# A change to a kernel

A Trainium2 kernel in Tile for eight cores. Each change is traced through the code before it is run; then its result is given, and at the end why.

## The inputs

From the reference program:

~~~python
kernel_name = 'mk_audio_tower_d1_tok_audfeat1024_r4_910d22'
~~~

The reference program's inputs, by name, type and shape, before any split over the cores:

~~~text
x: bfloat16 [32, 250, 256]
L0_tok_ln_gamma: bfloat16 [512]
L0_tok_ln_beta: bfloat16 [512]
L0_tok_W: bfloat16 [256, 512]
L0_tok_b: bfloat16 [256]
L0_attn_W_q: bfloat16 [256, 256]
L0_attn_W_k: bfloat16 [256, 256]
L0_attn_W_v: bfloat16 [256, 256]
L0_attn_b_q: bfloat16 [256]
L0_attn_b_k: bfloat16 [256]
L0_attn_b_v: bfloat16 [256]
L0_ffn_shared_up: bfloat16 [1024, 256]
L0_ffn_shared_gate: bfloat16 [1024, 256]
L0_ffn_shared_down: bfloat16 [256, 1024]
L0_ffn_routed_up: bfloat16 [7, 1024, 256]
L0_ffn_routed_gate: bfloat16 [7, 1024, 256]
L0_ffn_routed_down: bfloat16 [7, 256, 1024]
L0_ffn_router_w: bfloat16 [7, 256]
~~~

## The kernel

This version passes the check below.

~~~python
from concourse import bass, mybir
from concourse.dve_ops import TENSOR_TENSOR_REDUCE
from concourse.libnrt import PhysicalAddress, get_dma_mask_from_physical, logical_to_physical_core_id
from concourse.masks import make_identity
F32 = mybir.dt.float32
BF = mybir.dt.bfloat16
F16 = mybir.dt.float16
I32 = mybir.dt.int32
ACT = mybir.ActivationFunctionType
ALU = mybir.AluOpType
AX = mybir.AxisListType
CORES = ("core_a", "core_b", "hbm")
NB, T, D, FI, E, DFF = 4, 125, 256, 512, 7, 1024
TOK = NB * T
SL = 2 * TOK
GROUP = [list(range(8))]
GROUPS = [[7], [0, 1], [2, 3, 4], [5, 6]]
def input_shard_spec():
    return {
        "x": (CORES, None, None),
        "L0_ffn_shared_gate": (CORES, None),
        "L0_ffn_shared_up": (CORES, None),
        "L0_ffn_shared_down": (None, CORES),
        "L0_ffn_routed_gate": (None, CORES, None),
        "L0_ffn_routed_up": (None, CORES, None),
        "L0_ffn_routed_down": (None, None, CORES),
    }
def two(ap):
    return ap.rearrange("p (j t) -> p j t", j=2)
def kernel(tc, ins, outs):
    nc = tc.nc
    with (
        tc.sbuf_pool(name="const", bufs=1) as cp,
        tc.sbuf_pool(name="work", bufs=2) as wp,
        tc.psum_pool(name="psum", bufs=1) as pp,
    ):
        k = Kernel(tc, nc, ins, outs[0], cp, wp, pp)
        with tc.manual_schedule(engines={nc.tensor.engine, nc.scalar.engine, nc.vector.engine, nc.gpsimd.engine}):
            with tc.sbuf_pool(name="early", bufs=1) as ep:
                k.front(ep)
            with tc.sbuf_pool(name="late", bufs=1, reuse_waits="tile") as lp:
                k.ffn(lp)
class Kernel:
    def __init__(self, tc, nc, ins, out, cp, wp, pp):
        self.tc, self.nc, self.ins, self.out = tc, nc, ins, out
        self.cp, self.wp, self.pp = cp, wp, pp
    def bank(self, shape, dt, tag="g"):
        return self.pp.tile(shape, dt, name=tag, tag=tag, bufs=4 if tag == "g" else 2)
    def front(self, ep):
        nc, ins, cp, wp, tc = self.nc, self.ins, self.cp, self.wp, self.tc
        zero = ep.tile([128, 512], BF, name="zero")
        nc.vector.memset(zero[:], 0.0)
        xt = ep.tile([T, NB, FI], BF, name="xt")
        wtok = ep.tile([128, 2, FI], BF, name="wtok")
        xin = [ins["x"][b].rearrange("(t r) c -> t (r c)", r=2) for b in range(NB)]
        nc.scalar.preload_act_table_set("natural_log_exp_and_others")
        nc.scalar.dma_start(out=xt[:, 1, :], in_=xin[1])
        nc.scalar.dma_start(out=wtok[:], in_=ins["L0_tok_W"].rearrange("(k p) f -> p k f", p=128))
        for b in (0, 2, 3):
            nc.sync.dma_start(out=xt[:, b, :], in_=xin[b])
        gb = cp.tile([8, 128], BF, name="gb")
        rows = cp.tile([16, 128], BF, name="rows")
        nc.gpsimd.dma_start(out=gb[0:4, :], in_=ins["L0_tok_ln_gamma"].rearrange("(c p) -> c p", p=128))
        nc.gpsimd.dma_start(out=gb[4:8, :], in_=ins["L0_tok_ln_beta"].rearrange("(c p) -> c p", p=128))
        ident = self.ident = cp.tile([128, 128], BF, name="ident")
        make_identity(nc, ident[:])
        eps = cp.tile([128, 1], F32, name="eps")
        nc.gpsimd.memset(eps[:], 1e-5)
        ones = cp.tile([1, 128], BF, name="ones")
        nc.gpsimd.memset(ones[:], 1.0)
        btok = cp.tile([1, D], BF, name="btok")
        nc.gpsimd.dma_start(out=btok[:], in_=ins["L0_tok_b"].rearrange("(o d) -> o d", o=1))
        nc.gpsimd.dma_start(out=rows[0:2, :], in_=ins["L0_attn_b_q"].rearrange("(c p) -> c p", p=128))
        nc.gpsimd.dma_start(out=rows[2:16, :], in_=ins["L0_ffn_router_w"].rearrange("e (c p) -> (e c) p", p=128))
        bv = cp.tile([T, D], BF, name="bv")
        nc.gpsimd.dma_start(out=bv[:], in_=ins["L0_attn_b_v"].rearrange("(o d) -> o d", o=1).broadcast_to([T, D]))
        wq = ep.tile([128, 2, D], BF, name="wq")
        wk = ep.tile([128, 2, D], BF, name="wk")
        wv = ep.tile([128, 2, D], BF, name="wv")
        gn = ep.tile([128, 8, D], BF, name="gn")
        un = ep.tile([128, 8, D], BF, name="un")
        dn = ep.tile([128, 2, 8, 128], BF, name="dn")
        nc.sync.dma_start(out=gn[:, 7, :], in_=ins["L0_ffn_shared_gate"][:, :])
        nc.sync.dma_start(out=un[:, 7, :], in_=ins["L0_ffn_shared_up"][:, :])
        nc.sync.dma_start(out=dn[:, :, 7, :], in_=ins["L0_ffn_shared_down"].rearrange("(k p) f -> p k f", p=128))
        nc.sync.dma_start(out=wq[:], in_=ins["L0_attn_W_q"].rearrange("(k p) f -> p k f", p=128))
        nc.sync.dma_start(out=wk[:], in_=ins["L0_attn_W_k"].rearrange("(k p) f -> p k f", p=128))
        nc.sync.dma_start(out=wv[:], in_=ins["L0_attn_W_v"].rearrange("(k p) f -> p k f", p=128))
        for a, b in ((0, 2), (2, 7)):
            nc.sync.dma_start(out=gn[:, a:b, :], in_=ins["L0_ffn_routed_gate"][a:b].rearrange("e p h -> p e h"))
            nc.sync.dma_start(out=un[:, a:b, :], in_=ins["L0_ffn_routed_up"][a:b].rearrange("e p h -> p e h"))
            for k in range(2):
                nc.sync.dma_start(out=dn[:, k, a:b, :], in_=ins["L0_ffn_routed_down"][a:b, k * 128:(k + 1) * 128, :].rearrange("e p f -> p e f"))
        mine = self.mine = [ep.tile([128, len(g), 768], BF, name=f"mine{i}") for i, g in enumerate(GROUPS)]
        full = self.full = [cp.tile([128, 8, len(g), 768], BF, name=f"full{i}") for i, g in enumerate(GROUPS)]
        self.w = {e: full[i][:, :, j, :] for i, g in enumerate(GROUPS) for j, e in enumerate(g)}
        self.nw = 0
        def warm(n, tag=None):
            junk = self.bank([128, 512], F32) if tag else self.pp.tile([128, 512], F32, name="junk", tag=f"acc{self.nw % 2}")
            self.nw += not tag
            for _ in range(n):
                nc.tensor.matmul(junk[:], zero[:, 0:128], zero[:], start=True, stop=True)
        halves = []
        def wtrans(e):
            i, j = next((i, g.index(e)) for i, g in enumerate(GROUPS) if e in g)
            p = self.pp.tile([128, 768], BF, name="wt", tag=f"acc{self.nw % 2}")
            self.nw += 1
            for k in range(2):
                nc.tensor.transpose(p[:, k * 128:(k + 1) * 128], gn[:, e, k * 128:(k + 1) * 128], ident[:])
            for k in range(2):
                nc.tensor.transpose(p[:, 256 + k * 128:256 + (k + 1) * 128], un[:, e, k * 128:(k + 1) * 128], ident[:])
            for k in range(2):
                nc.tensor.transpose(p[:, 512 + k * 128:512 + (k + 1) * 128], dn[:, k, e, :], ident[:])
            for h in range(2):
                halves.append(lambda copy, h=h: copy(mine[i][:, j, h * 384:(h + 1) * 384], p[:, h * 384:(h + 1) * 384]))
        def evac(n=1, copy=nc.scalar.copy):
            for _ in range(n):
                halves.pop(0)(copy)
        def stats(src, mv, j, name):
            st = wp.tile([T, 6], F32, name=name + "st")
            nc.vector.bn_stats(st[:], src)
            return lambda: nc.vector.bn_aggr(mv[:, j, :], st[:])
        def rsqrt(mv, name):
            n = mv.shape[1]
            r = wp.tile([T, n], F32, name=f"{name}rs{n}")
            nc.scalar.activation(r[:], mv[:, :, 1], ACT.Ln, bias=eps[0:T, :])
            nc.scalar.activation(r[:], r[:], ACT.Exp, scale=-0.5)
            return r
        def normalise(dst, src, mv, r, j):
            nc.vector.tensor_scalar(dst, src, mv[:, j, 0:1], r[:, j:j + 1], ALU.subtract, ALU.mult)
        h1 = self.h2 = cp.tile([T, NB, D], F32, name="h1")
        hnT = ep.tile([128, 2, TOK], BF, name="hnT")
        xn = [ep.tile([T, 2, FI], BF, name=f"xn{g}") for g in range(2)]
        hn = [x[:, :, 0:D] for x in xn]
        xnT = [ep.tile([128, 4, 2, T], BF, name=f"xnT{g}") for g in range(2)]
        mv1 = [wp.tile([T, 2, 2], F32, name=f"mv1{g}") for g in range(2)]
        mv2 = [wp.tile([T, 2, 2], F32, name=f"mv2{g}") for g in range(2)]
        mv3 = [wp.tile([T, 2, 2], F32, name=f"mv3{g}") for g in range(2)]
        wtT = ep.tile([128, 4, D], BF, name="wtT")
        wtg = ep.tile([128, 4, D], BF, name="wtg")
        colf = cp.tile([128, 4], F32, name="colf")
        colb = cp.tile([128, 4], BF, name="colb")
        brow = cp.tile([1, D], BF, name="brow")
        S = [slice(2 * g * T, (2 * g + 2) * T) for g in range(2)]
        B2 = [slice(2 * g, 2 * g + 2) for g in range(2)]
        def x_transpose(g, j):
            p = self.bank([128, 4, T + 1], BF)
            for c in range(4):
                nc.tensor.transpose(p[:, c, 0:T], xn[g][:, j, c * 128:(c + 1) * 128], ident[0:T, 0:T])
            return lambda: (nc.scalar.copy if j else nc.vector.tensor_copy)(xnT[g][:, :, j, :], p[:, :, 0:T])
        def project(g, j):
            q = self.bank([T, D], F32)
            for c in range(4):
                nc.tensor.matmul(q[:], xnT[g][:, c, j, :], wtg[:, c, :], start=(c == 0), stop=False)
            def finish():
                nc.tensor.matmul(q[:], ones[:, 0:T], brow[:], start=False, stop=True)
                nc.scalar.activation(h1[:, 2 * g + j, :], q[:], ACT.Relu)
            return finish
        def hn_transpose(g):
            p = self.bank([128, 2, 2, T + 1], BF)
            for c in range(2):
                for j in range(2):
                    nc.tensor.transpose(p[:, c, j, 0:T], hn[g][:, j, c * 128:(c + 1) * 128], ident[0:T, 0:T])
            nc.vector.tensor_copy(hnT[:, :, S[g]].rearrange("p c (j t) -> p c j t", j=2), p[:, :, :, 0:T])
        qT = ep.tile([128, 2, TOK], BF, name="qT")
        kT = ep.tile([128, 2, TOK], BF, name="kT")
        bqs = cp.tile([128, 2], BF, name="bqs")
        rwt = cp.tile([128, 14], BF, name="rwt")
        self.rw = rwt[:].rearrange("p (e c) -> p c e", c=2)
        vt = ep.tile([T, NB, D], BF, name="vt")
        pe = ep.tile([T, NB, T], BF, name="pe")
        peT = ep.tile([T, NB, T], BF, name="peT")
        nmax = cp.tile([T, NB], F32, name="nmax")
        rinv = cp.tile([T, NB], F32, name="rinv")
        onec = cp.tile([128, 1], BF, name="onec")
        nc.gpsimd.memset(onec[:], 1.0)
        hn3 = self.hn3 = cp.tile([T, NB, D], F16, name="hn3")
        hn3T = self.hn3T = cp.tile([128, 2, TOK], BF, name="hn3T")
        ident16 = self.ident16 = cp.tile([128, 128], F16, name="ident16")
        nc.gpsimd.tensor_copy(ident16[:], ident[:])
        def qk(g):
            pk = self.bank([128, 2, 2 * T], F32)
            pq = self.bank([128, 2, 2 * T], F32)
            for p, w in ((pk, wk), (pq, wq)):
                for m in range(2):
                    for k in range(2):
                        nc.tensor.matmul(p[:, m, :], w[:, k, m * 128:(m + 1) * 128], hnT[:, k, S[g]], start=(k == 0), stop=(k == 1))
            nc.scalar.copy(kT[:, :, S[g]], pk[:])
            return lambda: nc.vector.tensor_scalar(qT[:, :, S[g]], pq[:], 0.0625, None, ALU.mult)
        def values(g):
            p = self.bank([T, 2, D], F32, "m")
            for j in range(2):
                b = 2 * g + j
                for k in range(2):
                    nc.tensor.matmul(p[:, j, :], hnT[:, k, b * T:(b + 1) * T], wv[:, k, :], start=(k == 0), stop=(k == 1))
            return lambda: nc.scalar.copy(vt[:, B2[g], :], p[:])
        def scores(g):
            sp = self.bank([T, 2, T], F32)
            for j in range(2):
                b = 2 * g + j
                kb = slice(b * T, (b + 1) * T)
                for k in range(2):
                    nc.tensor.matmul(sp[:, j, :], bqs[:, k:k + 1].broadcast_to([128, T]), kT[:, k, kb], start=(k == 0), stop=False)
                for k in range(2):
                    nc.tensor.matmul(sp[:, j, :], qT[:, k, kb], kT[:, k, kb], start=False, stop=(k == 1))
            return sp
        def rowmax(g, sp):
            nc.vector.tensor_reduce(nmax[:, B2[g]], sp[:], axis=AX.X, op=ALU.max, negate=True)
            for j in range(2):
                b = 2 * g + j
                nc.scalar.activation(pe[:, b, :], sp[:, j, :], ACT.Exp, bias=nmax[:, b:b + 1])
        def probs(g):
            p = self.bank([T, 2, T + 1], BF)
            for j in range(2):
                nc.tensor.transpose(p[:, j, 0:T], pe[:, 2 * g + j, :], ident[0:T, 0:T])
            nc.vector.tensor_copy(peT[:, B2[g], :], p[:, :, 0:T])
        def attend(g):
            z = self.bank([T, 2], F32, "m")
            p = self.bank([T, 2, D], F32)
            for j in range(2):
                nc.tensor.matmul(z[:, j:j + 1], peT[:, 2 * g + j, :], onec[0:T, :], start=True, stop=True)
            for j in range(2):
                b = 2 * g + j
                nc.tensor.matmul(p[:, j, :], peT[:, b, :], vt[:, b, :], start=True, stop=True)
            def add(j):
                b = 2 * g + j
                nc.vector.scalar_tensor_tensor(h1[:, b, :], p[:, j, :], rinv[:, b:b + 1], h1[:, b, :], ALU.mult, ALU.add)
            return lambda: nc.vector.reciprocal(rinv[:, B2[g]], z[:]), add
        def stats3(g):
            fs = [stats(h1[:, 2 * g + j, :], mv3[g], j, "c") for j in range(2)]
            for f in fs:
                f()
            return rsqrt(mv3[g], "c")
        def ln3(g, r):
            for j in range(2):
                b = 2 * g + j
                normalise(hn3[:, b, :], h1[:, b, :], mv3[g], r, j)
        def hn3_transpose(g):
            p = self.bank([128, 2, 2, T + 1], F16)
            for j in range(2):
                for c in range(2):
                    nc.tensor.transpose(p[:, c, j, 0:T], hn3[:, 2 * g + j, c * 128:(c + 1) * 128], ident16[0:T, 0:T])
            (nc.vector.tensor_copy if g else nc.scalar.copy)(hn3T[:, :, S[g]].rearrange("p c (j t) -> p c j t", j=2), p[:, :, :, 0:T])
        gather = tc.collective(replica_groups=GROUP, shared_outs=[f[:] for f in full], sems=len(GROUPS))
        cc = gather.__enter__()
        def send(i):
            cc.remote_dma_broadcast_einops(full[i][:], mine[i][:], remote_sem=cc.sems[i], repeat="R p e f -> S p R e f")
        warm(7)
        rp = self.bank([128, 8], BF, "m")
        nc.tensor.transpose(rp[:], gb[:], ident[0:8, 0:8])
        warm(1)
        def norm1(b, r):
            normalise(xn[b // 2][:, b % 2, :], xt[:, b, :], mv1[b // 2], r, b % 2)
        def stats1(b):
            return stats(xt[:, b, :], mv1[b // 2], b % 2, "a")
        def stats2(b):
            return stats(h1[:, b, :], mv2[b // 2], b % 2, "b")
        def scaled(c):
            nc.scalar.activation(wtg[:, c, :], pw[c // 2][:, c % 2, :], ACT.Copy, scale=colf[:, c:c + 1])
        a0 = stats1(0)
        a1 = stats1(1)
        a0()
        a1()
        r = rsqrt(mv1[0], "a")
        nc.vector.tensor_copy(colf[:], rp[:, 0:4])
        a0 = stats1(2)
        pw = []
        for h in range(2):
            p = self.pp.tile([128, 2, D], BF, name="pw", tag=f"acc{self.nw % 2}")
            self.nw += 1
            for c in range(2):
                for k in range(2):
                    nc.tensor.transpose(p[:, c, k * 128:(k + 1) * 128], wtok[:, k, (2 * h + c) * 128:(2 * h + c + 1) * 128], ident[:])
            pw.append(p)
        norm1(0, r)
        norm1(1, r)
        t0 = x_transpose(0, 0)
        t1 = x_transpose(0, 1)
        warm(3, "g")
        a1 = stats1(3)
        for c in range(4):
            scaled(c)
        t0()
        a0()
        a1()
        t1()
        r = rsqrt(mv1[1], "a")
        nc.vector.tensor_copy(colb[:], rp[:, 4:8])
        for h in range(2):
            nc.vector.tensor_copy(wtT[:, 2 * h:2 * h + 2, :], pw[h][:])
        q0 = project(0, 0)
        q1 = project(0, 1)
        bp = self.bank([1, D], F32, "m")
        nc.tensor.matmul(bp[:], ones[:, 0:1], btok[:], start=True, stop=False)
        for c in range(4):
            nc.tensor.matmul(bp[:], colb[:, c:c + 1], wtT[:, c, :], start=False, stop=(c == 3))
        nc.scalar.copy(brow[:], bp[:])
        norm1(2, r)
        norm1(3, r)
        t2 = x_transpose(1, 0)
        q0()
        q1()
        t3 = x_transpose(1, 1)
        t2()
        t3()
        a0 = stats2(0)
        a1 = stats2(1)
        a0()
        a1()
        r = rsqrt(mv2[0], "b")
        q2 = project(1, 0)
        q2()
        q3 = project(1, 1)
        q3()
        wtrans(7)
        warm(1, "g")
        for j in range(2):
            normalise(hn[0][:, j, :], h1[:, j, :], mv2[0], r, j)
        a0 = stats2(2)
        rp = self.bank([128, 16], BF, "m")
        nc.tensor.transpose(rp[:], rows[:], ident[0:16, 0:16])
        hn_transpose(0)
        evac(2)
        send(0)
        a1 = stats2(3)
        a0()
        a1()
        nc.vector.tensor_scalar(bqs[:], rp[:, 0:2], 0.0625, None, ALU.mult)
        nc.vector.tensor_copy(rwt[:], rp[:, 2:16])
        r = rsqrt(mv2[1], "b")
        for j in range(2):
            normalise(hn[1][:, j, :], h1[:, 2 + j, :], mv2[1], r, j)
        q0 = qk(0)
        q0()
        v0 = values(0)
        hn_transpose(1)
        v0()
        wtrans(0)
        wtrans(1)
        evac(1)
        for b in range(NB):
            nc.gpsimd.tensor_add(h1[:, b, :], h1[:, b, :], bv[:])
        self.constants()
        sp0 = scores(0)
        rowmax(0, sp0)
        q1 = qk(1)
        q1()
        v1 = values(1)
        v1()
        evac(1)
        probs(0)
        sp1 = scores(1)
        rowmax(1, sp1)
        evac(2)
        send(1)
        recip, add = attend(0)
        wtrans(2)
        recip()
        add(0)
        probs(1)
        add(1)
        recip, add = attend(1)
        wtrans(3)
        evac(2)
        recip()
        r0 = stats3(0)
        add(0)
        add(1)
        wtrans(4)
        warm(3, "g")
        evac(1)
        r1 = stats3(1)
        evac(1)
        ln3(0, r0)
        hn3_transpose(0)
        wtrans(5)
        ln3(1, r1)
        evac(2)
        nc.scalar.preload_act_table_set("silu_and_others")
        hn3_transpose(1)
        self.router()
        wtrans(6)
        evac(4, nc.vector.tensor_copy)
        send(2)
        send(3)
        for i in range(len(GROUPS)):
            cc.wait_inc(cc.sems[i], 16, acquire=[full[i][:]])
        gather.__exit__(None, None, None)
    def router(self):
        nc, cp = self.nc, self.cp
        lp = self.bank([T, NB, E], F32, "m")
        for b in range(NB):
            for k in range(2):
                nc.tensor.matmul(lp[:, b, :], self.hn3T[:, k, b * T:(b + 1) * T], self.rw[:, k, :], start=(k == 0), stop=(k == 1))
        iot = cp.tile([T, 2, NB, E], F32, name="iot")
        nc.gpsimd.iota(iot[:], pattern=[[0, 2], [0, NB], [1, E]], base=0, channel_multiplier=0, allow_small_or_imprecise_dtypes=True)
        lg = cp.tile([T, NB, 8], F32, name="lg")
        nc.gpsimd.memset(lg[:, :, E:], -3.0e38)
        nc.vector.tensor_copy(lg[:, :, 0:E], lp[:])
        mx = cp.tile([T, NB, 8], F32, name="mx")
        ix = cp.tile([T, NB, 8], mybir.dt.uint32, name="ix")
        for b in range(NB):
            nc.vector.max(mx[:, b, :], lg[:, b, :])
        for b in range(NB):
            nc.vector.max_index(ix[:, b, :], mx[:, b, :], lg[:, b, :])
        top = ix[:, :, 0:2].rearrange("p b i -> p i b").unsqueeze(3).broadcast_to([T, 2, NB, E])
        oh = self.oh = cp.tile([T, 2, NB, E], F32, name="oh")
        lt = cp.tile([T, 2, NB, E], F32, name="lt")
        mk = self.mk = cp.tile([T, NB, E], BF, name="mk")
        cm = self.cm = cp.tile([T, NB, E], BF, name="cm")
        nc.vector.tensor_tensor(oh[:], iot[:], top, ALU.is_equal)
        nc.vector.tensor_tensor(lt[:], iot[:], top, ALU.is_gt)
        nc.vector.tensor_tensor(mk[:], oh[:, 0], oh[:, 1], ALU.add)
        nc.vector.tensor_tensor(cm[:], lt[:, 0], lt[:, 1], ALU.add)
        ld = self.ld = cp.tile([T, NB, E], F32, name="ld")
        nc.vector.tensor_tensor(ld[:], lg[:, :, 0:E], mx[:, :, 0:1].broadcast_to([T, NB, E]), ALU.subtract)
        self.th = cp.tile([T, NB, E], F32, name="th")
    def slots_pe(self):
        nc = self.nc
        mk, cm = self.mk, self.cm
        sl = self.sl = self.bank([T, NB, E], F32, "m")
        nc.tensor.matmul(sl[:], self.upper[0:T, 0:T], mk[:], start=True, stop=False)
        for b in range(3):
            nc.tensor.matmul(sl[:, b + 1:, :], self.allone[0:T, 0:T], mk[:, b:b + 1, :].broadcast_to([T, 3 - b, E]), start=False, stop=False, skip_group_check=True)
        for b in range(NB):
            nc.tensor.matmul(sl[:], self.allone[0:T, 0:T], cm[:, b:b + 1, :].broadcast_to([T, NB, E]), start=False, stop=(b == 3))
        cn = self.cn = self.bank([T, 2, E], F32, "m")
        for i, src in enumerate((mk, cm)):
            for b in range(NB):
                nc.tensor.matmul(cn[:, i, :], self.allone[0:T, 0:T], src[:, b, :], start=(b == 0), stop=(b == 3))
    def constants(self):
        nc, cp = self.nc, self.cp
        allone = self.allone = cp.tile([128, 128], BF, name="allone")
        nc.gpsimd.memset(allone[:], 1.0)
        upper = self.upper = cp.tile([128, 128], BF, name="upper")
        nc.gpsimd.affine_select(upper[:], allone[:], pattern=[[1, 128]], compare_op=ALU.is_gt, fill=0.0, base=0, channel_multiplier=-1)
        slots16 = self.slots16 = cp.tile([T, SL], F16, name="slots16")
        nc.gpsimd.iota(slots16[:], pattern=[[1, SL]], base=0, channel_multiplier=0, allow_small_or_imprecise_dtypes=True)
        slotid = self.slotid = cp.tile([T, 8], F32, name="slotid")
        nc.gpsimd.iota(slotid[:], pattern=[[T, 8]], base=0, channel_multiplier=1, allow_small_or_imprecise_dtypes=True)
        xg = self.xg = cp.tile([128, 2, SL + TOK], BF, name="xg")
        nc.gpsimd.memset(xg[:, :, SL:], 0.0)
        yt = self.yt = [cp.tile([128, 2, TOK], BF, name=f"yt{i}") for i in range(2)]
        for t in yt:
            nc.gpsimd.memset(t[:], 0.0)
    def ffn(self, lp):
        tc, nc, cp, wp, pp = self.tc, self.nc, self.cp, self.wp, self.pp
        slots16, slotid, xg, yt = self.slots16, self.slotid, self.xg, self.yt
        acc = [pp.tile([T, 2, D], F32, name=f"acc{g}", tag=f"acc{g}") for g in range(2)]
        P = cp.tile([T, NB, SL], F16, name="P")
        s12 = cp.tile([T, 2, NB], F32, name="s12")
        cnt = cp.tile([1, 2, 8], I32, name="cnt")
        rng = cp.tile([T, 2, E], F32, name="rng")
        hbufs = [cp.tile([128, 8, TOK], BF, name="hs0"), lp.tile([128, 8, TOK], BF, name="hs1")]
        def slots_dve():
            nc.vector.memset(cnt[:], 1)
            tmp = cp.tile([T, 2, NB, E], F32, name="tmp")
            nc.vector.tensor_tensor(tmp[:], self.oh[:], self.sl[:].unsqueeze(1).broadcast_to([T, 2, NB, E]), ALU.mult)
            nc.vector.reduce_sum(s12[:], tmp[:], axis=AX.X)
            nc.vector.tensor_scalar(cnt[:, 0, 0:E], self.cn[0:1, 0, :], 1.0, None, ALU.max)
            nc.vector.tensor_copy(cnt[:, 1, 0:E], self.cn[0:1, 1, :])
            nc.vector.tensor_copy(rng[:, 0, :], self.cn[:, 1, :])
            nc.vector.tensor_tensor(rng[:, 1, :], self.cn[:, 0, :], rng[:, 0, :], ALU.add)
        pq = [wp.tile([T, TOK], F16, name=f"pq{i}", bufs=1) for i in range(2)]
        def build_p(h, b):
            c = slice(h * TOK, (h + 1) * TOK)
            q = pq[b % 2]
            nc.vector.tensor_scalar(q[:], slots16[:, c], s12[:, 0, b:b + 1], None, ALU.is_equal)
            nc.vector.tensor_scalar(P[:, b, c], slots16[:, c], s12[:, 1, b:b + 1], None, ALU.is_equal)
            if b % 2:
                for x in (b - 1, b):
                    nc.vector.tensor_tensor(P[:, x, c], P[:, x, c], pq[x % 2][:], ALU.add)
        def dispatch(h):
            for d in range(2):
                p = next_bank([128, TOK], F32) if h else self.bank([128, TOK], F32, "m")
                for b in range(NB):
                    nc.tensor.matmul(p[:], self.hn3[:, b, d * 128:(d + 1) * 128], P[:, b, h * TOK:(h + 1) * TOK], start=(b == 0), stop=(b == 3))
                nc.scalar.copy(xg[:, d, h * TOK:(h + 1) * TOK], p[:])
        ring = []
        def next_bank(shape, dt):
            ring.append(0)
            i = (len(ring) + 1) % 6
            return self.bank(shape, dt) if len(ring) <= 10 or i < 4 or self.last else pp.tile(shape, dt, name="ga", tag=f"acc{i - 4}")
        self.last = False
        w = self.w[7]
        hs = hbufs[0]
        def sgate(r):
            g = self.bank([128, TOK], F32)
            u = self.bank([128, TOK], F32)
            for k in range(2):
                nc.tensor.matmul(g[:], w[:, r, k * 128:(k + 1) * 128], self.hn3T[:, k, :], start=(k == 0), stop=(k == 1))
            for k in range(2):
                nc.tensor.matmul(u[:], w[:, r, 256 + k * 128:256 + (k + 1) * 128], self.hn3T[:, k, :], start=(k == 0), stop=(k == 1))
            s = wp.tile([128, TOK], BF, name="s")
            v = wp.tile([128, TOK], BF, name="v")
            nc.scalar.activation(s[:], g[:], ACT.Silu)
            nc.scalar.copy(v[:], u[:])
            nc.vector.tensor_tensor(hs[:, r, :], s[:], v[:], ALU.mult)
        def sdown(r):
            for b in range(NB):
                nc.tensor.matmul(acc[b // 2][:, b % 2, :], hs[:, r, b * T:(b + 1) * T], w[:, r, 512:768],
                                 start=(r == 0 and b % 2 == 0), stop=(r == 7), skip_group_check=True)
        why = "counts and offsets of a 500-token top-2 dispatch, clamped to at least 1 when written"
        def load_regs(eng, row, lo, hi):
            return nc.values_load_multi_w_load_instructions(
                cnt[0:1, row, :], engines=[eng.engine], min_val=lo, max_val=hi, skip_runtime_bounds_check_because=why)[1]
        def widths(eng):
            ns = load_regs(eng, 0, 1, TOK)
            for i in range(0, 8, 4):
                eng.move_shape([eng.shape_register(e) for e in range(i, i + 4)], [[(1, ns[e]), (1, 1), (1, 1), (1, 1)] for e in range(i, i + 4)])
        xes, hss, ms = {}, {}, {}
        def fetch(e):
            xes[e] = wp.tile([128, 2, TOK], BF, name="xe")
            if e == 0:
                nc.vector.tensor_copy(xes[e][:], xg[:, :, 0:TOK])
            else:
                nc.gpsimd.tensor_copy(xes[e][:], xg[:, :, bass.ds(offp[e], TOK)])
        pieces = [(h, b) for h in range(2) for b in range(NB)]
        for r in range(8):
            if r == 7:
                build_p(*pieces.pop(0))
                fetch(0)
                build_p(*pieces.pop(0))
            sgate(r)
            if r == 0:
                nc.scalar.activation(self.th[:], self.ld[:], ACT.Tanh, scale=0.5)
            if r == 1:
                self.slots_pe()
                slots_dve()
            if 1 <= r < 7:
                build_p(*pieces.pop(0))
            if r == 3:
                widths(nc.tensor)
            if r == 4:
                widths(nc.scalar)
            if r == 5:
                widths(nc.vector)
                offv = load_regs(nc.vector, 1, 0, SL)
                offp = load_regs(nc.gpsimd, 1, 0, SL)
            if r == 6:
                dispatch(0)
            if r >= 2:
                sdown(r - 2)
        def dyn(eng, e, ap):
            return ap.shape_from_register(eng.shape_register(e))
        iw = cp.tile([T, 2, 2 * (T + E)], F16, name="iw")
        for q in range(2):
            for c in (0, T + 2 * E):
                nc.gpsimd.tensor_copy(iw[:, q, c:c + T], self.ident16[0:T, 0:T])
        W = iw[:, :, T:T + 2 * E].rearrange("t q (j e) -> t q j e", j=2)
        ws = cp.tile([T, 8], F32, name="ws")
        em = cp.tile([T, 8, E], F32, name="em")
        sw = cp.tile([T, 8, 2, E], F32, name="sw")
        def weight_ops():
            v = nc.vector
            ex = cp.tile([T, NB, E], F32, name="ex")
            den = cp.tile([T, NB, E], F32, name="den")
            zs = cp.tile([T, NB], F32, name="zs")
            ts = cp.tile([T, NB], F32, name="ts")
            em2 = cp.tile([T, 8, E], F32, name="em2")
            sid = slotid[:].unsqueeze(2).broadcast_to([T, 8, E])
            return [
                lambda: v.tensor_scalar(den[:], self.th[:], -1.0, 1.0, ALU.mult, ALU.add),
                lambda: v.reciprocal(den[:], den[:]),
                lambda: v.scalar_tensor_tensor(ex[:], self.th[:], 1.0, den[:], ALU.add, ALU.mult),
                lambda: v.reduce_sum(zs[:], ex[:], axis=AX.X),
                lambda: v.tensor_tensor(ex[:], ex[:], self.mk[:], ALU.mult),
                lambda: v.reduce_sum(ts[:], ex[:], axis=AX.X),
                lambda: v.scalar_tensor_tensor(ts[:], zs[:], 1e-9, ts[:], ALU.mult, ALU.add),
                lambda: v.reciprocal(ts[:], ts[:]),
                lambda: v.tensor_tensor(W, ex[:].rearrange("t (q j) e -> t q j e", j=2), ts[:].rearrange("t (q j) -> t q j", j=2).unsqueeze(3).broadcast_to([T, 2, 2, E]), ALU.mult),
                lambda: v.tensor_tensor(em[:], sid, rng[:, 0:1, :].broadcast_to([T, 8, E]), ALU.is_ge),
                lambda: v.tensor_tensor(em2[:], sid, rng[:, 1:2, :].broadcast_to([T, 8, E]), ALU.is_lt),
                lambda: v.tensor_tensor(em[:], em[:], em2[:], ALU.mult),
            ]
        later = []
        def then(n, op):
            later.append([n, op])
        def run_later():
            for x in [x for x in later if x[0] == 0]:
                x[1]()
            later[:] = [[n - 1, op] for n, op in later if n]
        def block(s):
            for q in range(2):
                p = next_bank([T, 2 * (T + E)], F32)
                for j in range(2):
                    c = slice(j * T, j * T + T + E)
                    ci = slice(j * (T + E), (j + 1) * (T + E))
                    nc.tensor.matmul(p[:, c], P[:, 2 * q + j, s * T:(s + 1) * T], iw[:, q, ci], start=(j == 0), stop=(j == 1), skip_group_check=True)
                def out(p=p, q=q):
                    src = p[:].rearrange("t (j c) -> t j c", j=2)[:, :, 0:T]
                    dst = cs[:, s, 2 * q * T:(2 * q + 2) * T].rearrange("t (j c) -> t j c", j=2)
                    (nc.vector.tensor_copy if q else nc.scalar.copy)(dst, src)
                    nc.vector.tensor_tensor(sw[:, s, q, :], p[:, T:T + E], em[:, s, :], ALU.mult)
                then(0, out)
            if s == 7:
                then(2, lambda: nc.vector.reduce_sum(ws[:], sw[:].rearrange("t s q e -> t s (q e)"), axis=AX.X))
        ya = lp.tile([128, 2, SL + TOK], BF, name="ya")
        ys = lp.tile([T, 8, D], BF, name="ys")
        cs = lp.tile([T, 8, TOK], BF, name="cs")
        def rgate(e, r):
            pe = lambda ap: dyn(nc.tensor, e, ap)
            w, x = self.w[e], xes[e]
            if r == 0:
                hss[e] = hbufs[(e + 1) % 2]
            g = next_bank([128, TOK], F32)
            u = next_bank([128, TOK], F32)
            for k in range(2):
                nc.tensor.matmul(pe(g[:]), w[:, r, k * 128:(k + 1) * 128], pe(x[:, k, :]), start=(k == 0), stop=(k == 1))
            for k in range(2):
                nc.tensor.matmul(pe(u[:]), w[:, r, 256 + k * 128:256 + (k + 1) * 128], pe(x[:, k, :]), start=(k == 0), stop=(k == 1))
            s = wp.tile([128, TOK], BF, name="s")
            nc.scalar.activation(dyn(nc.scalar, e, s[:]), dyn(nc.scalar, e, g[:]), ACT.Silu)
            dv = lambda ap: dyn(nc.vector, e, ap)
            nc.vector.custom_op(TENSOR_TENSOR_REDUCE, out=dv(hss[e][:, r, :]), in0=dv(u[:]), in1=dv(s[:]), s0=0.0, s1=1.0)
        def rdown(e, r):
            pe = lambda ap: dyn(nc.tensor, e, ap)
            w = self.w[e]
            if r == 0:
                ms[e] = [self.bank([128, TOK], F32, "m") for c in range(2)]
            for c in range(2):
                nc.tensor.matmul(pe(ms[e][c][:]), w[:, r, 512 + c * 128:512 + (c + 1) * 128], pe(hss[e][:, r, :]), start=(r == 0), stop=(r == 7))
            if r == 7:
                y = yt[e % 2]
                for c in range(2):
                    if c and e == E - 1:
                        nc.vector.tensor_copy(dyn(nc.vector, e, y[:, c, :]), dyn(nc.vector, e, ms[e][c][:]))
                    else:
                        nc.scalar.activation(dyn(nc.scalar, e, y[:, c, :]), dyn(nc.scalar, e, ms[e][c][:]), ACT.Copy)
                if e >= E - 2:
                    then(0, lambda: nc.vector.tensor_copy(ya[:, :, bass.ds(offv[e], TOK)], y[:]))
                else:
                    nc.gpsimd.tensor_copy(ya[:, :, bass.ds(offp[e], TOK)], y[:])
        def slots_major(s):
            p = self.bank([T, D], BF)
            for c in range(2):
                nc.tensor.transpose(p[:, c * 128:(c + 1) * 128], ya[:, c, s * T:(s + 1) * T], self.ident[:])
            if s % 2:
                nc.vector.tensor_scalar(ys[:, s, :], p[:], ws[:, s:s + 1], None, ALU.mult)
            else:
                nc.scalar.activation(ys[:, s, :], p[:], ACT.Copy, scale=ws[:, s:s + 1])
        sums = []
        def add_block(b, s):
            if not sums:
                sums.extend(pp.tile([T, 2, D], F32, name=f"sum{g}", tag=f"acc{g}") for g in range(2))
            nc.tensor.matmul(sums[b // 2][:, b % 2, :], cs[:, s, b * T:(b + 1) * T], ys[:, s, :], start=(s == 0 and b % 2 == 0), stop=(s == 7), skip_group_check=True)
        def add_blocks(lo, hi):
            for s in range(lo, hi):
                for b in range(NB):
                    add_block(b, s)
        pending = []
        sh = lp.tile([T, NB, D], F32, name="sh")
        fin = [lp.tile([T, D], BF, name=f"fin{b}") for b in range(NB)]
        allf = [lp.tile([T, 7, D], BF, name=f"allf{b}") for b in range(NB)]
        wops = weight_ops()
        when = [(2, 5), (3, 4), (3, 6), (4, 4), (4, 6), (5, 3), (5, 5), (5, 7)]
        sdown(6)
        for e in range(E):
            self.last = e == E - 1
            for r in range(8):
                rgate(e, r)
                run_later()
                if (e, r) == (0, 0):
                    sdown(7)
                if e == 0 and r < 2:
                    g = slice(2 * r, 2 * r + 2)
                    nc.scalar.copy(sh[:, g, :], acc[r][:])
                    nc.gpsimd.tensor_tensor(self.h2[:, g, :], sh[:, g, :], self.h2[:, g, :], ALU.add)
                if (e, r) == (0, 2):
                    dispatch(1)
                if (e, r) == (0, 5):
                    fetch(1)
                if r == 0 and 1 <= e < E - 1:
                    fetch(e + 1)
                if wops and e:
                    wops.pop(0)()
                if (e, r) in when:
                    block(when.index((e, r)))
                if e == 6 and r >= 5:
                    slots_major(r - 5)
                    if r == 7:
                        slots_major(3)
                pending.append((e, r))
                while len(pending) > (4 if pending[0][1] == 0 else 3):
                    rdown(*pending.pop(0))
        for x in pending:
            rdown(*x)
        run_later()
        add_blocks(0, 2)
        for s in range(4, 8):
            slots_major(s)
        for b in (0, 2):
            for s in (2, 3):
                add_block(b, s)
        for b in (0, 2, 1, 3):
            for s in range(2 if b % 2 else 4, 8):
                add_block(b, s)
            nc.vector.tensor_tensor(fin[b][:], sums[b // 2][:, b % 2, :], self.h2[:, b, :], ALU.add)
        self.deliver(fin, allf)
    def deliver(self, fin, allf):
        tc, nc = self.tc, self.nc
        o = self.out.rearrange("(r b) t d -> b t r d", b=NB)
        order = (0, 2, 1, 3)
        with tc.collective(replica_groups=GROUP, shared_outs=[a[:] for a in allf], sems=NB) as cc:
            for arm in tc.SwitchCoreId([nc.gpsimd.engine, nc.sync.engine], n=256):
                rank = arm.logical % 8
                chip = arm.logical - rank
                phys = [logical_to_physical_core_id(chip + r, arm.node_id_4, trn_type="TRN2") for r in range(8)]
                masks = [get_dma_mask_from_physical(p, phys[0]) for p in phys]
                assert phys[rank] == arm.pa.phys
                to = PhysicalAddress.from_phys(phys[0])
                if rank:
                    for b in order:
                        cc.remote_dma(allf[b][:, rank - 1, :], fin[b][:], remote_sem=cc.sems[b], pid=to.pnc, routing_id=to.rid, dma_engine_mask=masks[rank])
                else:
                    inc = sum(m.bit_count() for m in masks[1:])
                    cc.wait_entry_barrier(synchronizes=[a[:] for a in allf])
                    for b in order:
                        nc.sync.dma_start(out=o[b][:, 0], in_=fin[b][:])
                    for b in order:
                        cc.wait_inc(cc.sems[b], inc, acquire=[allf[b][:]])
                    for b in order:
                        nc.sync.dma_start(out=o[b][:, 1:], in_=allf[b][:])
~~~

## The check

Each version is built for the chip and then run in the instruction-level simulator with its race detector on. The run must end, and the outputs must be finite and agree with the reference within bounds. A version can fail by a data race, a semaphore race, a deadlock, NaN or inf, wrong values, a read of memory that it has not written, or a refusal by the build. The simulator fills memory that was never written with NaN and refuses most reads of bytes that still belong to an earlier tile. Tile gives a tile its slot at its first write; tiles of one tag take their slots in the order in which the code first writes them, while other ready work may be reordered; a deadlock over slots is found when the kernel is built.

## Change 1, to the kernel above

~~~diff
--- before.py
+++ after.py
@@ -587,12 +587,10 @@
                     c = slice(j * T, j * T + T + E)
                     ci = slice(j * (T + E), (j + 1) * (T + E))
                     nc.tensor.matmul(p[:, c], P[:, 2 * q + j, s * T:(s + 1) * T], iw[:, q, ci], start=(j == 0), stop=(j == 1), skip_group_check=True)
-                def out(p=p, q=q):
-                    src = p[:].rearrange("t (j c) -> t j c", j=2)[:, :, 0:T]
-                    dst = cs[:, s, 2 * q * T:(2 * q + 2) * T].rearrange("t (j c) -> t j c", j=2)
-                    (nc.vector.tensor_copy if q else nc.scalar.copy)(dst, src)
-                    nc.vector.tensor_tensor(sw[:, s, q, :], p[:, T:T + E], em[:, s, :], ALU.mult)
-                then(0, out)
+                src = p[:].rearrange("t (j c) -> t j c", j=2)[:, :, 0:T]
+                dst = cs[:, s, 2 * q * T:(2 * q + 2) * T].rearrange("t (j c) -> t j c", j=2)
+                then(q, lambda dst=dst, src=src: nc.scalar.copy(dst, src))
+                then(1 - q, lambda p=p, q=q: nc.vector.tensor_tensor(sw[:, s, q, :], p[:, T:T + E], em[:, s, :], ALU.mult))
             if s == 7:
                 then(2, lambda: nc.vector.reduce_sum(ws[:], sw[:].rearrange("t s q e -> t s (q e)"), axis=AX.X))
         ya = lp.tile([128, 2, SL + TOK], BF, name="ya")
~~~

### Trace

1. The diff, in order.
- The closure `out` in `block` goes. It ran copy then multiply for each `q`, all at delay 0.
- `src` (PSUM `p`, columns 0:T of each half) and `dst` (`cs[:, s, ...]`, BF) are now computed at call time. The copy is always `nc.scalar.copy`, at delay `q`.
- The multiply `sw[:, s, q, :] = p[:, T:T+E] * em[:, s, :]` is queued at delay `1 - q`.
- Touched: `next_bank` tiles (tag `g`, 4 slots; `acc0`/`acc1`, 1 slot each), `cs`, `sw`, `later`.

2. Do the lambdas capture the right values? `dst`, `src`, `p` and `q` are default arguments. `s` is the parameter of one `block` call, so later calls do not alter it. The first lambda takes two defaults, and `x[1]()` passes nothing. This closes.

3. Is the scalar copy legal? ScalarE reads PSUM F32 at any element-aligned address and writes BF to SBUF. The shape is `[T, 2, T]` on both sides, and q=0 already used this form. The multiply stays on VectorE with one PSUM input, `p`; `em` is SBUF. Both are legal.

4. Delays: `rgate` and then `run_later` come before `block` in each trip. Block 0 at (2,5): (2,6) runs copy q0 and multiply q1; (2,7) runs multiply q0 and copy q1. Middle, block 4 at (4,6): (4,7) and (5,0). Last, block 7 at (5,7): (6,0) and (6,1), with the reduce at delay 2, so (6,2). All 16 slices of `sw` are written before `reduce_sum` reads them. `slots_major(0)` first reads `ws` at (6,5). `cs` is first read in `add_blocks(0, 2)`, after the loop. No unwritten read.

5. Are `em` and `W` ready? Twelve `wops` are popped one per trip from (1,0), ending at (2,3), before block 0 at (2,5). This closes.

6. Can a bank be requested again before its delayed reader is issued? Let a block take calls n, n+1. The next trip takes n+2, n+3 and issues the delay-0 reads. The following trip takes n+4, n+5 and then issues the delay-1 reads. Call n+6 is the first reuse in the ring of six. If a block follows in that trip, as (3,4) to (3,6), its calls n+6, n+7 come after `run_later`. Thus even the `acc` tags with one slot have their readers ahead of the reuse. The steady state closes.

7. `self.last` breaks the six-ring at e=6. Calls through block 7: 48 rgates × 2 = 96, `dispatch(1)` 2, eight blocks 16, total 114. Block 7 holds 113 and 114: i = 114%6 = 0 and 115%6 = 1, both tag `g`. (6,0) takes 115, 116, i = 2, 3, both `g`. (6,1) takes 117, 118; i = 4, 5 would be `acc`, but `self.last` forces `g`. Tiles 113 and 114 still each have a reader issued only after `rgate(6, 1)`.
Is that a cycle? Under strict rotation it would be: matmul 117 would wait for multiply q0, which follows the VectorE op of (6,1), which needs matmul 118. But the allocator takes slots from a free pool at first write. Tiles 115 and 116 have all their readers (Silu and `TENSOR_TENSOR_REDUCE`) issued in (6,0), and those depend on nothing in (6,1). Their two slots come free and serve 117 and 118, while 113 and 114 keep theirs. Tensor waits a little, and the delayed reads follow. From (6,2) all four slots circulate. No cycle under a free pool, though the margin is zero.

8. Other readers of `g`: `slots_major` starts at (6,5), after the delayed reads. The `sums` tiles on `acc0`/`acc1` come after the loop; block 7 is not on those tags. No new conflict.

9. PSUM bank conflict: ScalarE and VectorE both read each `p`, now in different trips. Tile orders two engines on one bank, and the old q=0 path also had both engines. Queue order: q1 copies after Silu of the same trip, and no Tensor work before them depends on them apart from slot release. This closes.

10. Values: the same products and copies, with only the engine of the q=1 copy changed. Both round F32 to BF within bounds.

11. The riskiest access is the delayed read of 113/114 across (6,1). It closes on the (6,0) tiles, whose readers are already issued and which free two `g` slots. A slot deadlock at build is the remaining risk, should slots rotate strictly. The forecast is a pass.

Verdict before the run: it passes the check (chance of passing: 62 in 100).

### Result

The version passed the check.

## Why change 1 passed

A near version deadlocked:

~~~text
concourse.bass_interp.DeadlockException: Deadlock detected!
Tile xe_1377 (needed by I-1378, InstTensorCopy from kernel.py::517) is waiting for a slot of tag 'xe' (without tag= or offset=, a tile's tag is its name) of pool 'work' (bufs=2); all of that tag's slots are held by xe_1154, xe_1263.
Tile ga_1348 (needed by I-1349, InstMatmult from kernel.py::589) is waiting for a slot of tag 'acc1' of pool 'psum' (bufs=1); all of that tag's slots are held by ga_1313.
If the tiles on a line above must be live at the same time, raise bufs= for their tag or give some of them another tag.
[cut]
~~~

From that version to this one:

~~~diff
--- before.py
+++ after.py
@@ -591,7 +591,7 @@
                 dst = cs[:, s, 2 * q * T:(2 * q + 2) * T].rearrange("t (j c) -> t j c", j=2)
                 then(q, lambda dst=dst, src=src: nc.scalar.copy(dst, src))
-                then(q + 1, lambda p=p, q=q: nc.vector.tensor_tensor(sw[:, s, q, :], p[:, T:T + E], em[:, s, :], ALU.mult))
+                then(1 - q, lambda p=p, q=q: nc.vector.tensor_tensor(sw[:, s, q, :], p[:, T:T + E], em[:, s, :], ALU.mult))
             if s == 7:
-                then(3, lambda: nc.vector.reduce_sum(ws[:], sw[:].rearrange("t s q e -> t s (q e)"), axis=AX.X))
+                then(2, lambda: nc.vector.reduce_sum(ws[:], sw[:].rearrange("t s q e -> t s (q e)"), axis=AX.X))
         ya = lp.tile([128, 2, SL + TOK], BF, name="ya")
         ys = lp.tile([T, 8, D], BF, name="ys")
~~~

The delicate place is PSUM slot reuse between blocks two trips apart. Calls of `next_bank` number 63 and 64 for the block at (3,4); call 64, q=1, gives `i = 5`, so tag `acc1`, which has one slot. The block at (3,6) takes calls 69 and 70, and call 70 wants `acc1` again. Here `then(q, ...)` and `then(1 - q, ...)` cap every reader at delay 1. The last readers are therefore issued by `run_later()` in trip (3,6), which stands before `block(...)`.

The near version had `then(q + 1, ...)`: the q=1 multiply had delay 2 and came at (3,7). The matmul of call 70 then waited for a VectorE read that stands behind the (3,7) `TENSOR_TENSOR_REDUCE`, whose matmuls stand behind call 70 on TensorE. `manual_schedule` lists both engines, so neither order gives way. The message shows a block matmul, I-1349, wanting `acc1` held by ga_1313; likely call 70 against call 64. The `xe` line is likely a consequence: the matmuls that would release an older `xe` stand behind the stuck one.

The deciding rule is from the code and message: a single slot's last reader must not stand, in kept order, behind work that waits for the next tile's first write. The reduce at delay 2 still follows all `sw` writes.

The trace in hindsight. The forecast was right. Step 6 decided it: with delays of at most 1, the readers of calls n and n+1 are issued in the trip of n+4 and n+5, before n+6 and n+7 reuse their slots, `acc` tags included. The recount agrees: 114 calls through block 7, the last two on tag `g`, and the twelve weight operations end at (2,3). Step 7 rested on slots coming from a free pool when `self.last` changes the rotation at e=6; the pass settles its open doubt about a slot deadlock at build. Bank safety on the chip was not run.

To carry over. When reads of a rotating PSUM tile are postponed by trips in a manually ordered schedule, number the allocations and check that the last postponed reader is issued before the write that reuses the slot, starting with one-slot tags and the closest pair of blocks.
